# A change to a kernel

A Trainium2 kernel in raw Bass. Each change is traced through the code before it is run; then its result is given, and at the end why.

## The inputs

The reference program's inputs, by name, type and shape:

~~~text
x: float32 [3125, 256]
src: int32 [53125]
dst: int32 [53125]
edge_attr_96: float32 [53125, 96]
edge_weight1: float32 [53125, 1]
L0_gnn_W_msg: float32 [512, 256]
L0_gnn_b_msg: float32 [256]
L0_gnn_W_upd: float32 [512, 256]
L0_gnn_b_upd: float32 [256]
L0_gnn_gamma: float32 [256]
L0_gnn_beta: float32 [256]
L1_gnn_u: float32 [8, 64]
L1_gnn_W1: float32 [608, 1024]
L1_gnn_b1: float32 [1024]
L1_gnn_W2: float32 [1024, 256]
L1_gnn_b2: float32 [256]
L2_gnn_Wc: float32 [256, 240]
L2_gnn_Wp: float32 [64, 16]
L2_gnn_attn_src: float32 [1, 4, 64]
L2_gnn_attn_dst: float32 [1, 4, 64]
L2_gnn_pos_attn_src: float32 [1, 4, 16]
L2_gnn_pos_attn_dst: float32 [1, 4, 16]
L2_gnn_att_comb: float32 [4, 2]
L3_gnn_W_pool: float32 [256, 256]
L3_gnn_b_pool: float32 [256]
L3_gnn_W_self: float32 [256, 256]
L3_gnn_b_self: float32 [256]
L3_gnn_W_neigh: float32 [256, 256]
L3_gnn_b_neigh: float32 [256]
~~~

## The kernel

This version passes the check below. Parts that the changes do not touch are left out, as marked.

~~~python
from contextlib import ExitStack
import concourse.bass as bass
from concourse import mybir
F32 = mybir.dt.float32
BF16 = mybir.dt.bfloat16
I32 = mybir.dt.int32
ALU = mybir.AluOpType
ACT = mybir.ActivationFunctionType
P = 128
N = 3125
E = 53125
D = 256
NT = 125
NB = N // NT
WN = N + P
TG = 4
GE = TG * P
SLOTS = 4
T = -(-E // (GE * SLOTS)) * TG * SLOTS
# ... lines 20 to 28 left out
H = 4
# ... lines 30 to 40 left out
def freed(i, s, buffers):
    return i * SLOTS + (s + 1 + CREDIT - buffers)
def tiles_before(i, s, t):
    return i * (SLOTS * TG) + (s * TG + t + CREDIT)
def hold(eng, sem, value, least=1):
    value = value if isinstance(value, int) else eng.to_reg(value)
    eng.wait_ge(sem, least)
    eng.wait_ge(sem, value)
def pipelined(eng, stages):
    for g in range(-max(ahead for _, ahead in stages), 0):
        for stage, ahead in stages:
            if g + ahead >= 0:
                stage(0, g + ahead)
    with eng.Fori(0, NI - 1) as i:
        for s in range(SLOTS):
            for stage, ahead in stages:
                k = s + ahead
                stage(i + 1 if k >= SLOTS else i, k % SLOTS)
    for s in range(SLOTS):
        for stage, ahead in stages:
            if s + ahead < SLOTS:
                stage(NI - 1, s + ahead)
class Kernel:
    def __init__(self, nc, ctx, a, out):
        self.nc, self.ctx, self.a, self.out = nc, ctx, a, out
        self.before = {}
# ... lines 67 to 75 left out
    def ps(self, name, shape, ctx):
        size = 1
        for n in shape[1:]:
            size *= n
        banks = ctx.enter_context(self.nc.psum_tensor(name, [shape[0], -(-size // BANK) * BANK], F32))
        flat = banks[:, 0:size]
        if len(shape) == 3:
            return flat.rearrange("p (a b) -> p a b", a=shape[1])
        if len(shape) == 4:
            return flat.rearrange("p (a b c) -> p a b c", a=shape[1], b=shape[2])
        return flat
# ... lines 87 to 97 left out
    def prepare(self):
# ... lines 99 to 111 left out
        self.ones = sb("ones", [P, P])
# ... lines 113 to 117 left out
        with ExitStack() as ctx:
# ... lines 119 to 152 left out
            with nc.Block() as block:
# ... lines 154 to 160 left out
                def _(dve):
# ... lines 162 to 173 left out
                    nc.vector.memset(self.ones[:], 1.0)
# ... lines 175 to 187 left out
                    link(nc.vector.scalar_tensor_tensor(out=rel_end[:], in0=rel[:], scalar=1.0, in1=flag[:],
                                                        op0=ALU.add, op1=ALU.mult))
                    link(nc.vector.tensor_scalar(rel_end[:], rel_end[:], -1.0, None, ALU.add))
# ... lines 191 to 193 left out
                    link(nc.vector.tensor_scalar(other[:], flag[:], -FLT, FLT, ALU.mult, ALU.add))
                    link(nc.vector.scalar_tensor_tensor(out=mask[:], in0=flag[:], scalar=-FLT, in1=other[:],
                                                        op0=ALU.mult, op1=ALU.add))
# ... lines 197 to 202 left out
                def _(t):
                    t.wait_ge(chain, lines_made)
                    for k, rows in enumerate((src_f, rel, rel_end, w_rows)):
                        for q in range(RQ):
                            last = nc.tensor.transpose(psT[k][:, q * RT:(q + 1) * RT], rows[:, q, :],
# ... lines 208 to 218 left out
    def normalize(self, name):
        nc = self.nc
        chain, root, rstd, made = (self.sem(f"{name}_{k}") for k in ("stats", "root", "rstd", "h"))
        turned, kept = self.sem(f"{name}_turned"), self.sem(f"{name}_kept")
        with ExitStack() as ctx:
            st = self.sb(f"{name}_st", [NT, NB, 6], ctx=ctx)
            mv = self.sb(f"{name}_mv", [NT, NB, 2], ctx=ctx)
            sd = self.sb(f"{name}_sd", [NT, NB], ctx=ctx)
            rs = self.sb(f"{name}_rs", [NT, NB], ctx=ctx)
            nm = self.sb(f"{name}_nm", [NT, NB], ctx=ctx)
            ps = [self.ps(f"{name}_ps{k}", [P, 2, P], ctx) for k in range(2)]
            with nc.Block() as block:
                @block.vector
                def _(dve):
                    for b in range(NB):
                        nc.vector.bn_stats(st[:, b, :], self.x[:, b, :]).then_inc(chain, 1)
                    for b in range(NB):
                        dve.wait_ge(chain, b + 1)
                        nc.vector.bn_aggr(mv[:, b, :], st[:, b, :]).then_inc(chain, 1)
                    dve.wait_ge(chain, 2 * NB)
                    nc.vector.tensor_scalar(sd[:], mv[:, :, 1], EPS, None, ALU.add).then_inc(chain, 1)
                    dve.wait_ge(root, 1)
                    nc.vector.reciprocal(rs[:], sd[:]).then_inc(chain, 1)
                    dve.wait_ge(chain, 2 * NB + 2)
                    nc.vector.scalar_tensor_tensor(out=nm[:], in0=mv[:, :, 0], scalar=-1.0, in1=rs[:],
                                                   op0=ALU.mult, op1=ALU.mult).then_inc(rstd, 1)
                    for b in range(NB):
                        dve.wait_ge(turned, b + 1)
                        nc.vector.tensor_copy(self.hT[:, :, b * NT:(b + 1) * NT], ps[b % 2][:, :, 0:NT]).then_inc(kept, 1)
                @block.scalar
                def _(act):
                    act.wait_ge(chain, 2 * NB + 1)
                    nc.scalar.activation(sd[:], sd[:], ACT.Sqrt).then_inc(root, 1)
                    act.wait_ge(rstd, 1)
                    for b in range(NB):
                        nc.scalar.activation(self.h[:, b, :], self.x[:, b, :], ACT.Relu, scale=rs[:, b:b + 1],
                                             bias=nm[:, b:b + 1]).then_inc(made, 1)
                @block.tensor
                def _(t):
                    for b in range(NB):
                        t.wait_ge(made, b + 1)
                        if b >= 2:
                            t.wait_ge(kept, b - 1)
                        for k in range(2):
                            last = nc.tensor.transpose(ps[b % 2][:, k, 0:NT], self.h[:, b, k * P:(k + 1) * P],
                                                       self.ident[0:NT, 0:NT])
                        last.then_inc(turned, 1)
    def clear(self, name, tile):
        with self.nc.Block() as block:
            @block.gpsimd
            def _(pool):
                self.nc.gpsimd.memset(tile[:], 0.0)
    def start_events(self, engine, events):
        for event in events:
            engine.sem_inc(event, CREDIT)
    def sum_pass(self, name, table, width, window_table, window_width, attention):
        nc = self.nc
        ev = {k: self.sem(f"{name}_{k}") for k in (
            "one_hots", "expanded", "added", "weighed", "summed", "tile_added", "logit", "exps")}
        with ExitStack() as ctx:
            index = self.sb(f"{name}_index", [P, SLOTS, TG], I32, ctx)
            rows = self.sb(f"{name}_rows", [P, SLOTS, TG, width], ctx=ctx)
            line = self.sb(f"{name}_line", [P, SLOTS, GE], BF16, ctx)
            window = self.sb(f"{name}_window", [P, SLOTS, TG, window_width], ctx=ctx)
            by_node = self.sb(f"{name}_by_node", [P, SLOTS, GE], ctx=ctx)
# ... lines 284 to 297 stand in the diff
                        sp.dma_start(line[:, s, :], self.place_line[bass.ds(i * (SLOTS * GE) + s * GE, GE)]
                                     .partition_broadcast(P)).then_inc(self.line_in[s], 16)
                        hold(sp, ev["expanded"], freed(i, s, SLOTS))
                        for t, base in enumerate(self.bases(mybir.EngineType.SP, i, s)):
                            sp.dma_start(window[:, s, t, :], window_table[bass.ds(base, P), :]
                                         ).then_inc(self.window_in[s], 16)
                    pipelined(sp, [(fetch, 0)])
                @block.gpsimd
# ... lines 306 to 311 stand in the diff
                                bass.IndirectOffsetOnAxis(ap=index[:, s, t:t + 1], axis=0)
                            ).then_inc(self.rows_in[s], 16)
                    pipelined(pool, [(gather, 0)])
                @block.vector
                def _(dve):
                    self.start_events(dve, [ev["one_hots"], ev["added"], ev["logit"], ev["tile_added"]])
                    def one_hots(i, s):
                        dve.wait_ge(ev["summed"], freed(i, s, SLOTS))
                        dve.wait_ge(*self.landed(self.line_in, i, s))
                        nc.vector.tensor_scalar(by_node[:, s, :], line[:, s, :], self.partition[:, 0:1], None,
                                                ALU.is_equal)
                        place = self.place[:, bass.ds(i * (SLOTS * TG) + s * TG, TG)]
                        nc.vector.tensor_tensor(by_edge[:, s, :, :],
                                                self.columns[:].unsqueeze(1).to_broadcast([P, TG, P]),
                                                place.unsqueeze(2).to_broadcast([P, TG, P]),
                                                ALU.is_equal).then_inc(ev["one_hots"], 1)
# ... lines 328 to 334 stand in the diff
                        dve.wait_ge(*self.landed(self.rows_in, i, s, TG))
# ... lines 336 to 349 stand in the diff
                        b = s % 2
                        for t in range(TG):
                            last = nc.vector.tensor_tensor(
                                rows[:, s, t, 0:D].rearrange("p (h d) -> p h d", h=H),
                                rows[:, s, t, 0:D].rearrange("p (h d) -> p h d", h=H),
                                exps[:, b, t, :].unsqueeze(2).to_broadcast([P, H, HD]), ALU.mult)
                        last.then_inc(ev["weighed"], 1)
                    def accumulate(i, s):
                        bases = self.bases(mybir.EngineType.DVE, i, s)
                        dve.wait_ge(ev["summed"], ready(i, s))
                        for t, base in enumerate(bases):
# ... lines 361 to 374 stand in the diff
                        act.wait_ge(ev["added"], ready(i, s))
                        nc.scalar.activation(rows[:, s, :, :], rows[:, s, :, :], ACT.Relu).then_inc(ev["weighed"], 1)
                    def exp(i, s):
                        act.wait_ge(ev["added"], ready(i, s))
                        act.wait_ge(ev["summed"], freed(i, s, 2))
                        nc.scalar.activation(exps[:, s % 2, :, :], logit[:, s % 2, :, :],
                                             ACT.Exp).then_inc(ev["exps"], 1)
                    self.start_events(act, [ev["exps"]] if attention else [ev["weighed"]])
                    pipelined(act, [(exp if attention else relu, 0)])
                @block.tensor
                def _(pe):
                    self.start_events(pe, [ev["expanded"], ev["summed"]])
# ... lines 387 to 409 stand in the diff
        self.pass_over(self.window_in, TG)
    def max_pass(self, name, blocks, outT, table=None, weighted=False, sums=None):
        nc = self.nc
        nk, width = len(blocks), sum(blocks)
        bw = blocks[0]
        ev = {k: self.sem(f"{name}_{k}") for k in (
            "weighed", "turned", "scanned", "back", "kept", "ends", "placed", "stored", "tile_added")}
        with ExitStack() as ctx:
            index = self.sb(f"{name}_index", [P, SLOTS, TG], I32, ctx)
            rows = self.sb(f"{name}_rows", [P, SLOTS, TG, width], ctx=ctx)
            line = self.sb(f"{name}_line", [P, SLOTS, GE], BF16, ctx)
            scan = self.sb(f"{name}_scan", [bw, 2, nk, GE], ctx=ctx)
# ... lines 422 to 431 stand in the diff
                    def mask(i, s):
                        hold(sp, ev["scanned"], freed(i, s, SLOTS))
                        sp.dma_start(line[:, s, :], self.mask_line[bass.ds(i * (SLOTS * GE) + s * GE, GE)]
                                     .partition_broadcast(P)).then_inc(self.line_in[s], 16)
                    def fetch_index(i, s):
                        hold(sp, ev["turned"], freed(i, s, SLOTS))
                        sp.dma_start(index[:, s, :], self.source[:, bass.ds(i * (SLOTS * TG) + s * TG, TG)]
                                     ).then_inc(self.index_in[s], 16)
                        mask(i, s)
                    def fetch_attributes(i, s):
                        hold(sp, ev["placed"], freed(i, s, SLOTS))
                        if isinstance(i, int) and i == NI - 1 and s == SLOTS - 1:
                            left = FULL - (NG - 1) * TG
                            src = self.a["edge_attr_96"]
                            sp.dma_start(rows[:, s, 0:left, :], src[(FULL - left) * P:FULL * P, :].rearrange(
                                "(t p) f -> p t f", p=P)).then_inc(self.index_in[s], 16)
                            sp.dma_start(rows[0:REST, s, left, :], src[FULL * P:E, :]).then_inc(self.index_in[s], 16)
                        else:
                            sp.dma_start(rows[:, s, :, :], self.a["edge_attr_96"][
                                bass.ds(i * (SLOTS * GE) + s * GE, GE), :].rearrange("(t p) f -> p t f", p=P)
                            ).then_inc(self.index_in[s], 16)
                        mask(i, s)
                    pipelined(sp, [(fetch_index if table is not None else fetch_attributes, 0)])
                if table is not None:
                    @block.gpsimd
                    def _(pool):
                        def gather(i, s):
                            hold(pool, *self.landed(self.index_in, i, s), least=16)
                            for t in range(TG):
                                nc.gpsimd.indirect_dma_start(
                                    rows[:, s, t, :], None, table,
                                    bass.IndirectOffsetOnAxis(ap=index[:, s, t:t + 1], axis=0)
                                ).then_inc(self.rows_in[s], 16)
                        pipelined(pool, [(gather, 0)])
                def rows_landed(eng, i, s):
                    if table is not None:
                        eng.wait_ge(*self.landed(self.rows_in, i, s, TG))
                    else:
                        sem, value = self.landed(self.index_in, i, s)
                        last = isinstance(i, int) and i == NI - 1 and s == SLOTS - 1
                        eng.wait_ge(sem, value + 16 if last else value)
                @block.scalar
                def _(act):
                    self.start_events(act, [ev["kept"], ev["stored"]] + ([ev["weighed"]] if weighted else []))
                    def weigh(i, s):
                        rows_landed(act, i, s)
                        for t in range(TG):
                            w = self.weight[:, bass.ds(i * (SLOTS * TG) + (s * TG + t), 1)]
                            last = nc.scalar.activation(rows[:, s, t, :], rows[:, s, t, :], ACT.Copy, scale=w)
                        last.then_inc(ev["weighed"], 1)
                    def keep(i, s):
                        act.wait_ge(ev["back"], ready(i, s))
                        act.wait_ge(ev["placed"], freed(i, s, SLOTS))
                        nc.scalar.copy(by_edge[:, s, :, :], ps_back[:]).then_inc(ev["kept"], 1)
                    def store(i, s):
                        bases = self.bases(mybir.EngineType.Activation, i, s)
                        act.wait_ge(ev["placed"], ready(i, s))
                        for t, base in enumerate(bases):
# ... lines 490 to 496 stand in the diff
                    def run_scan(i, s):
                        dve.wait_ge(ev["placed"], freed(i, s, SLOTS))
                        place = self.place_end[:, bass.ds(i * (SLOTS * TG) + s * TG, TG)]
                        first_hots = nc.vector.tensor_tensor(
                            ends[:, s, :, :], self.columns[:].unsqueeze(1).to_broadcast([P, TG, P]),
                            place.unsqueeze(2).to_broadcast([P, TG, P]), ALU.is_equal)
                        if sums is not None:
                            place = self.place[:, bass.ds(i * (SLOTS * TG) + s * TG, TG)]
                            first_hots = nc.vector.tensor_tensor(
                                every[:, s, :, :], self.columns[:].unsqueeze(1).to_broadcast([P, TG, P]),
                                place.unsqueeze(2).to_broadcast([P, TG, P]), ALU.is_equal)
                        first_hots.then_inc(ev["ends"], 1)
                        dve.wait_ge(*self.landed(self.line_in, i, s))
                        dve.wait_ge(ev["turned"], ready(i, s))
                        dve.wait_ge(ev["back"], freed(i, s, 2))
# ... lines 512 to 518 stand in the diff
                        bases = self.bases(mybir.EngineType.DVE, i, s)
                        dve.wait_ge(ev["placed"], ready(i, s))
# ... lines 521 to 529 stand in the diff
                    def turn(i, s):
                        if weighted:
# ... lines 532 to 541 stand in the diff
                        hold(pe, ev["scanned"], ready(i, s))
                        hold(pe, ev["kept"], freed(i, s, 1))
                        for t in range(TG):
                            for k in range(nk):
                                last = nc.tensor.transpose(ps_back[:, t, k * bw:(k + 1) * bw],
                                                           scan[:, s % 2, k, t * P:(t + 1) * P],
                                                           self.ident[0:bw, 0:bw])
                        last.then_inc(ev["back"], 1)
                    def put(i, s):
                        pe.wait_ge(ev["kept"], ready(i, s))
# ... lines 552 to 569 stand in the diff
            self.pass_over(self.rows_in, TG)
        else:
            self.pass_over(self.index_in, 1, more=(SLOTS - 1,))
    def row(self, vector, parts=NT):
        return vector.partition_broadcast(parts)
    def message_tables(self):
        nc, a = self.nc, self.a
        self.source_table = nc.dram_tensor("message_source_table", [N, D], F32).ap()
        self.window_table = nc.dram_tensor("message_window_table", [WN, D], F32).ap()
        loads, made, copied, biased, stores, clear = (self.sem(f"msg_{k}") for k in (
            "loads", "made", "copied", "biased", "stores", "clear"))
        with ExitStack() as ctx:
            w = self.sb("msg_w", [P, 2, 2 * D], ctx=ctx)
# ... lines 583 to 590 stand in the diff
                    for half in range(2):
                        sp.dma_start(w[:, :, half * D:(half + 1) * D],
                                     a["L0_gnn_W_msg"][half * D:(half + 1) * D, :].rearrange("(k p) n -> p k n", p=P)
                                     ).then_inc(loads, 16)
                    sp.dma_start(bias[:], self.row(a["L0_gnn_b_msg"])).then_inc(loads, 16)
                    sp.wait_ge(clear, 1)
                    sp.dma_start(self.window_table[N:WN, :], zero[:]).then_inc(stores, 16)
                    for b in range(NB):
                        sp.wait_ge(copied, b + 1)
                        sp.dma_start(self.source_table[b * NT:(b + 1) * NT, :], out[:, b, 0:D]).then_inc(stores, 16)
                        sp.wait_ge(biased, b + 1)
                        sp.dma_start(self.window_table[b * NT:(b + 1) * NT, :], out[:, b, D:2 * D]).then_inc(stores, 16)
                    sp.wait_ge(stores, 16 * (2 * NB + 1))
                @block.gpsimd
                def _(pool):
                    nc.gpsimd.memset(zero[:], 0.0).then_inc(clear, 1)
                    nc.gpsimd.memset(self.aggT[:], 0.0)
                @block.tensor
                def _(pe):
                    pe.wait_ge(loads, 48)
                    for b in range(NB):
                        if b >= 2:
                            pe.wait_ge(copied, b - 1)
                            pe.wait_ge(biased, b - 1)
                        for half, ps in enumerate((ps_source, ps_window)):
                            for k in range(2):
                                last = nc.tensor.matmul(ps[b % 2][:], self.hT[:, k, b * NT:(b + 1) * NT],
                                                        w[:, k, half * D:(half + 1) * D], start=k == 0, stop=k == 1)
                        last.then_inc(made, 1)
                @block.scalar
                def _(act):
                    for b in range(NB):
                        act.wait_ge(made, b + 1)
                        nc.scalar.copy(out[:, b, 0:D], ps_source[b % 2][:]).then_inc(copied, 1)
                @block.vector
                def _(dve):
                    dve.wait_ge(loads, 48)
                    for b in range(NB):
                        dve.wait_ge(made, b + 1)
                        nc.vector.tensor_tensor(out[:, b, D:2 * D], ps_window[b % 2][:], bias[:],
                                                ALU.add).then_inc(biased, 1)
    def message_update(self):
        nc, a = self.nc, self.a
        loads, made, added, relued, chain, root, scaled = (self.sem(f"upd_{k}") for k in (
            "loads", "made", "added", "relued", "chain", "root", "scaled"))
        u = self.h
        with ExitStack() as ctx:
            w = self.sb("upd_w", [P, 4, D], ctx=ctx)
            bias, gamma, beta = (self.sb(f"upd_{k}", [NT, D], ctx=ctx) for k in ("bias", "gamma", "beta"))
            st = self.sb("upd_st", [NT, NB, 6], ctx=ctx)
            mv = self.sb("upd_mv", [NT, NB, 2], ctx=ctx)
            sd, rs, nm = (self.sb(f"upd_{k}", [NT, NB], ctx=ctx) for k in ("sd", "rs", "nm"))
            ps = [self.ps(f"upd_ps{k}", [NT, D], ctx) for k in range(2)]
            with nc.Block() as block:
                @block.sync
                def _(sp):
                    sp.dma_start(w[:], a["L0_gnn_W_upd"].rearrange("(k p) n -> p k n", p=P)).then_inc(loads, 16)
                    for t, k in ((bias, "b_upd"), (gamma, "gamma"), (beta, "beta")):
                        sp.dma_start(t[:], self.row(a[f"L0_gnn_{k}"])).then_inc(loads, 16)
                @block.tensor
                def _(pe):
                    pe.wait_ge(loads, 64)
                    for b in range(NB):
                        if b >= 2:
                            pe.wait_ge(added, b - 1)
# ... lines 656 to 661 left out
                def _(act):
                    for b in range(NB):
                        act.wait_ge(added, b + 1)
# ... lines 665 to 672 left out
                def _(dve):
                    dve.wait_ge(loads, 64)
                    for b in range(NB + 1):
                        if b < NB:
                            dve.wait_ge(made, b + 1)
                            nc.vector.tensor_tensor(u[:, b, :], ps[b % 2][:], bias[:], ALU.add).then_inc(added, 1)
# ... lines 679 to 685 left out
                    nc.vector.tensor_scalar(sd[:], mv[:, :, 1], EPS, None, ALU.add).then_inc(chain, 1)
# ... lines 687 to 691 left out
                    nc.vector.tensor_tensor(self.x[:], self.x[:], beta[:].unsqueeze(1).to_broadcast([NT, NB, D]),
                                            ALU.add).then_inc(chain, 1)
                    for b in range(NB):
                        dve.wait_ge(scaled, b + 1)
                        nc.vector.tensor_tensor(u[:, b, :], u[:, b, :], gamma[:], ALU.mult).then_inc(chain, 1)
                        if b > 0:
                            dve.wait_ge(chain, 2 * NB + 4 + b)
                            nc.vector.tensor_tensor(self.x[:, b - 1, :], self.x[:, b - 1, :], u[:, b - 1, :], ALU.add)
                    dve.wait_ge(chain, 3 * NB + 4)
                    nc.vector.tensor_tensor(self.x[:, NB - 1, :], self.x[:, NB - 1, :], u[:, NB - 1, :], ALU.add)
    def mlp(self, maxT, sums):
        nc, a = self.nc, self.a
        loads, chain, means, graph, b1_made, hidden, relued, outer, added, based = (self.sem(f"mlp_{k}") for k in (
            "loads", "chain", "means", "graph", "b1_made", "hidden", "relued", "outer", "added", "based"))
        HB = HID // P
        with ExitStack() as ctx:
# ... lines 708 to 717 left out
            with nc.Block() as block:
# ... lines 719 to 729 left out
                def _(pool):
                    nc.gpsimd.tensor_tensor(self.x[:], self.x[:], self.h[:], ALU.add).then_inc(based, 1)
                    pool.wait_ge(loads, 160)
                    pool.wait_ge(based, 1)
                    nc.gpsimd.tensor_tensor(self.x[:], self.x[:], b2[:].unsqueeze(1).to_broadcast([NT, NB, D]),
                                            ALU.add).then_inc(based, 1)
                @block.vector
                def _(dve):
                    cnt = sums[:, 1, 0:N]
# ... lines 739 to 742 left out
                    nc.vector.tensor_tensor(cnt, cnt, sums[:, 0, 0:N], ALU.mult).then_inc(means, 1)
                    dve.wait_ge(graph, 1)
                    nc.vector.tensor_tensor(b1[:], b1[:], ps_g[:], ALU.add).then_inc(b1_made, 1)
                    dve.wait_ge(based, 2)
                    for b in range(NB):
                        dve.wait_ge(outer, b + 1)
                        nc.vector.tensor_tensor(self.x[:, b, :], self.x[:, b, :], ps_o[b % 2][:], ALU.add
                                                ).then_inc(added, 1)
# ... lines 751 to 763 left out
                def _(pe):
# ... lines 765 to 771 left out
                    for c0, cn in CHUNKS:
                        moving = [self.hT[:, 0, c0:c0 + cn], self.hT[:, 1, c0:c0 + cn], sums[:, 0, c0:c0 + cn],
                                  maxT[:, 0, c0:c0 + cn], sums[:, 1, c0:c0 + cn]]
# ... lines 775 to 783 left out
                        for t in range(cn // NT):
                            if b >= 2:
                                pe.wait_ge(added, b - 1)
# ... lines 787 to 791 left out
    def attention_tables(self):
        nc, a = self.nc, self.a
        AW = D + H
        folds_made = 0
        self.attention_table = nc.dram_tensor("att_table", [N, AW], F32).ap()
        self.head_table = nc.dram_tensor("att_heads", [N, H], F32).ap()
# ... lines 798 to 800 left out
        with ExitStack() as ctx:
# ... lines 802 to 805 left out
            comb = self.sb("att_comb", [P, H, 2], ctx=ctx)
            own = self.sb("att_own", [P, 2, H], ctx=ctx)
            own_b = self.sb("att_own_b", [P, 2, H], ctx=ctx)
            own_p = self.sb("att_own_p", [U, H], ctx=ctx)
            own_pb = self.sb("att_own_pb", [U, H], ctx=ctx)
            fold = self.sb("att_fold", [P, 2, 2, H], ctx=ctx)
            fold_p = self.sb("att_fold_p", [U, 2, H], ctx=ctx)
            w = self.sb("att_w", [P, 2, D + 2 * H], ctx=ctx)
            out = self.sb("att_out", [NT, NB, AW], ctx=ctx)
            ps_t = self.ps("att_ps_t", [P, 2, 2, P], ctx)
            ps_v = self.ps("att_ps_v", [P, 2, 2 * H], ctx)
            ps = [self.ps(f"att_ps{k}", [NT, D + 2 * H], ctx) for k in range(2)]
            ps_d = [self.ps(f"att_ps_d{k}", [H, 512], ctx) for k in range(2)]
            with nc.Block() as block:
# ... lines 820 to 836 left out
                def _(pool):
                    nc.gpsimd.memset(wc[:], 0.0).then_inc(clears, 1)
                    nc.gpsimd.memset(wp[:], 0.0).then_inc(clears, 1)
                    nc.gpsimd.iota(own[:], pattern=[[P, 2], [-HD, H]], base=0, channel_multiplier=1,
                                   allow_small_or_imprecise_dtypes=True).then_inc(marks, 1)
                    nc.gpsimd.iota(own_p[:], pattern=[[-POS, H]], base=0, channel_multiplier=1,
# ... lines 843 to 846 left out
                def _(dve):
# ... lines 848 to 872 left out
                    nc.vector.tensor_copy(w[:, :, D:D + 2 * H], ps_v[:]).then_inc(rhs, 1)
# ... lines 874 to 877 left out
                def _(pe):
# ... lines 879 to 899 left out
                    for c, (c0, cn) in enumerate(CHUNKS):
                        if c >= 2:
                            pe.wait_ge(dkept, c - 1)
                        for k in range(2):
                            last = nc.tensor.matmul(ps_d[c % 2][:, 0:cn], w[:, k, D + H:D + 2 * H],
# ... lines 905 to 911 left out
    def logit_table(self, largestT):
        nc = self.nc
        self.logit_rows = nc.dram_tensor("logit_window_table", [WN, 2 * H], F32).ap()
        chain, made, kept, clear, stores = (self.sem(f"log_{k}") for k in ("chain", "made", "kept", "clear", "stores"))
        with ExitStack() as ctx:
            out = self.sb("log_out", [NT, NB, 2 * H], ctx=ctx)
            zero = self.sb("log_zero", [P, 2 * H], ctx=ctx)
            ps = self.ps("log_ps", [NT, NB, 2 * H], ctx)
            with nc.Block() as block:
# ... lines 921 to 924 left out
                def _(dve):
                    m, d = largestT[:, 0, 0:N], self.dstT[:, 0:N]
                    nc.vector.tensor_tensor(m, m, d, ALU.add).then_inc(chain, 1)
# ... lines 928 to 933 left out
                def _(pe):
                    pe.wait_ge(chain, 2)
                    for b in range(NB):
                        nodes = slice(b * NT, (b + 1) * NT)
                        nc.tensor.transpose(ps[:, b, 0:H], self.dstT[:, nodes], self.ident[0:H, 0:H])
                        last = nc.tensor.transpose(ps[:, b, H:2 * H], largestT[:, 0, nodes], self.ident[0:H, 0:H])
# ... lines 940 to 947 left out
    def attention_update(self):
        nc = self.nc
        marks, chain, spread, inverted, divided, turned, added, based = (self.sem(f"fin_{k}") for k in (
            "marks", "chain", "spread", "inverted", "divided", "turned", "added", "based"))
        with ExitStack() as ctx:
            own = self.sb("fin_own", [H, D], ctx=ctx)
            less = self.sb("fin_less", [H, D], ctx=ctx)
# ... lines 955 to 957 left out
            with nc.Block() as block:
                @block.gpsimd
                def _(pool):
                    nc.gpsimd.iota(own[:], pattern=[[1, D]], base=0, channel_multiplier=-HD,
                                   allow_small_or_imprecise_dtypes=True).then_inc(marks, 1)
                    nc.gpsimd.tensor_tensor(self.x[:], self.x[:], self.h[:], ALU.add).then_inc(based, 1)
                @block.vector
                def _(dve):
                    den = self.denomT[:, 0:N]
                    nc.vector.tensor_scalar(den, den, 1e-30, None, ALU.max).then_inc(chain, 1)
# ... lines 968 to 974 left out
                    for c0, cn in CHUNKS:
                        for k in range(2):
# ... lines 977 to 979 left out
                            at = self.aggT[:, k, c0:c0 + cn]
                            nc.vector.tensor_tensor(at, at, inv[:, n % 2, 0:cn], ALU.mult).then_inc(divided, 1)
                            n += 1
                    dve.wait_ge(based, 1)
                    for b in range(NB):
                        dve.wait_ge(turned, b + 1)
                        nc.vector.tensor_tensor(self.x[:, b, :], self.x[:, b, :], ps[b % 2][:], ALU.add
                                                ).then_inc(added, 1)
                @block.tensor
                def _(pe):
# ... lines 990 to 999 left out
                    for b in range(NB):
                        if b >= 2:
                            pe.wait_ge(added, b - 1)
# ... lines 1003 to 1006 left out
    def pool_table(self):
        nc, a = self.nc, self.a
        loads, turned, kept, made, added, relued, stores = (self.sem(f"pool_{k}") for k in (
            "loads", "turned", "kept", "made", "added", "relued", "stores"))
        names = ("pool", "self", "neigh")
        self.wT = {k: self.sb(f"w_{k}T", [P, 2, D]) for k in names}
        with ExitStack() as ctx:
# ... lines 1014 to 1018 left out
            with nc.Block() as block:
# ... lines 1020 to 1030 left out
                def _(pe):
# ... lines 1032 to 1039 left out
                    for b in range(NB):
                        if b >= 2:
                            pe.wait_ge(added, b - 1)
# ... lines 1043 to 1047 left out
                def _(dve):
# ... lines 1049 to 1053 left out
                    for b in range(NB):
                        dve.wait_ge(made, b + 1)
                        nc.vector.tensor_tensor(out[:, b, :], ps[b % 2][:], bias[:], ALU.add).then_inc(added, 1)
                @block.scalar
                def _(act):
                    for b in range(NB):
                        act.wait_ge(added, b + 1)
                        nc.scalar.activation(out[:, b, :], out[:, b, :], ACT.Relu).then_inc(relued, 1)
    def pool_update(self):
        nc, a = self.nc, self.a
        loads, made, biased, added, stores = (self.sem(f"out_{k}") for k in (
            "loads", "made", "biased", "added", "stores"))
        with ExitStack() as ctx:
            b_self, b_neigh = (self.sb(f"out_{k}", [NT, D], ctx=ctx) for k in ("b_self", "b_neigh"))
            ps = [self.ps(f"out_ps{k}", [NT, D], ctx) for k in range(2)]
            with nc.Block() as block:
                @block.sync
                def _(sp):
                    sp.dma_start(b_self[:], self.row(a["L3_gnn_b_self"])).then_inc(loads, 16)
                    sp.dma_start(b_neigh[:], self.row(a["L3_gnn_b_neigh"])).then_inc(loads, 16)
                    for b in range(NB):
                        sp.wait_ge(added, b + 1)
# ... lines 1076 to 1078 left out
                def _(pool):
                    pool.wait_ge(loads, 32)
                    for k, bias in enumerate((b_self, b_neigh)):
                        if k:
                            pool.wait_ge(biased, k)
                        nc.gpsimd.tensor_tensor(self.x[:], self.x[:], bias[:].unsqueeze(1).to_broadcast([NT, NB, D]),
                                                ALU.add).then_inc(biased, 1)
                @block.tensor
                def _(pe):
                    for b in range(NB):
                        if b >= 2:
                            pe.wait_ge(added, b - 1)
# ... lines 1091 to 1096 left out
                def _(dve):
                    dve.wait_ge(biased, 2)
                    for b in range(NB):
                        dve.wait_ge(made, b + 1)
                        nc.vector.tensor_tensor(self.x[:, b, :], self.x[:, b, :], ps[b % 2][:], ALU.add
                                                ).then_inc(added, 1)
def build(nc, a, out):
    with ExitStack() as ctx:
# ... lines 1105 to 1108 left out
        k.sum_pass("msg", k.source_table, D, k.window_table, D, attention=False)
        k.message_update()
        k.normalize("norm1")
        with ExitStack() as layer:
            maxT = k.sb("maxT", [AF, 1, WN], ctx=layer)
            sums = k.sb("sums", [AF, 2, WN], ctx=layer)
            k.clear("attr_clear", sums)
            k.max_pass("attr", [AF], maxT, sums=sums)
            k.mlp(maxT, sums)
        k.normalize("norm2")
        with ExitStack() as layer:
            k.dstT = k.sb("dstT", [H, N], ctx=layer)
            k.denomT = k.sb("denomT", [H, WN], ctx=layer)
            largestT = k.sb("largestT", [H, 1, WN], ctx=layer)
            k.attention_tables()
            k.max_pass("logit", [H], largestT, table=k.head_table)
            k.logit_table(largestT)
            k.sum_pass("att", k.attention_table, D + H, k.logit_rows, 2 * H, attention=True)
# ... lines 1127 to 1129 left out
        k.max_pass("pool_max", [P, P], k.aggT, table=k.source_table, weighted=True)
# ... lines 1131 to 1152 left out
~~~

## The check

Each version is built for the chip and then run in the instruction-level simulator with its race detector on. The run must end, and the outputs must be finite and agree with the reference within bounds. A version can fail by a data race, a semaphore race, a deadlock, NaN or inf, wrong values, a read of memory that it has not written, or a refusal by the build. The simulator fills memory that was never written with NaN and refuses most reads of bytes that still belong to an earlier tile.

## Change 1, to the kernel above

~~~diff
--- before.py
+++ after.py
@@ -284,14 +284,14 @@
             by_edge = self.sb(f"{name}_by_edge", [P, SLOTS, TG, P], ctx=ctx)
             logit = self.sb(f"{name}_logit", [P, 2, TG, H], ctx=ctx)
             exps = self.sb(f"{name}_exps", [P, 2, TG, H], ctx=ctx)
-            ps_window = self.ps(f"{name}_ps_window", [P, TG, window_width], ctx)
-            ps_sum = self.ps(f"{name}_ps_sum", [P, TG, 2, P], ctx)
-            ps_den = self.ps(f"{name}_ps_den", [P, TG, P], ctx)
+            ps_window = [self.ps(f"{name}_ps_window{b}", [P, TG, window_width], ctx) for b in range(2)]
+            ps_sum = [self.ps(f"{name}_ps_sum{b}", [P, TG, 2, P], ctx) for b in range(2)]
+            ps_den = [self.ps(f"{name}_ps_den{b}", [P, TG, P], ctx) for b in range(2)] if attention else None
             with nc.Block() as block:
                 @block.sync
                 def _(sp):
                     def fetch(i, s):
-                        hold(sp, ev["summed"], freed(i, s, SLOTS))
+                        hold(sp, ev["added"], freed(i, s, SLOTS))
                         sp.dma_start(index[:, s, :], self.source[:, bass.ds(i * (SLOTS * TG) + s * TG, TG)]
                                      ).then_inc(self.index_in[s], 16)
                         hold(sp, ev["one_hots"], freed(i, s, SLOTS))
@@ -306,6 +306,7 @@
                 def _(pool):
                     def gather(i, s):
                         hold(pool, *self.landed(self.index_in, i, s), least=16)
+                        hold(pool, ev["summed"], freed(i, s, SLOTS))
                         for t in range(TG):
                             nc.gpsimd.indirect_dma_start(
                                 rows[:, s, t, :], None, table,
@@ -328,7 +329,7 @@
                     def add(i, s):
                         dve.wait_ge(ev["expanded"], ready(i, s))
                         dve.wait_ge(*self.landed(self.rows_in, i, s, TG))
-                        nc.vector.tensor_tensor(rows[:, s, :, :], ps_window[:], rows[:, s, :, :],
+                        nc.vector.tensor_tensor(rows[:, s, :, :], ps_window[s % 2][:], rows[:, s, :, :],
                                                 ALU.add).then_inc(ev["added"], 1)
                     def make_logit(i, s):
                         dve.wait_ge(ev["expanded"], ready(i, s))
@@ -336,14 +337,14 @@
                         b = s % 2
                         step = lambda k: (i * (2 * SLOTS) + (2 * s + k + CREDIT))
                         dve.wait_ge(ev["weighed"], freed(i, s, 2))
-                        nc.vector.tensor_tensor(logit[:, b, :, :], rows[:, s, :, D:D + H], ps_window[:, :, 0:H],
+                        nc.vector.tensor_tensor(logit[:, b, :, :], rows[:, s, :, D:D + H], ps_window[b][:, :, 0:H],
                                                 ALU.add).then_inc(ev["logit"], 1)
                         dve.wait_ge(ev["logit"], step(1))
                         nc.vector.scalar_tensor_tensor(out=logit[:, b, :, :], in0=logit[:, b, :, :], scalar=0.2,
                                                        in1=logit[:, b, :, :], op0=ALU.mult,
                                                        op1=ALU.max).then_inc(ev["logit"], 1)
                         dve.wait_ge(ev["logit"], step(2))
-                        nc.vector.tensor_tensor(logit[:, b, :, :], logit[:, b, :, :], ps_window[:, :, H:2 * H],
+                        nc.vector.tensor_tensor(logit[:, b, :, :], logit[:, b, :, :], ps_window[b][:, :, H:2 * H],
                                                 ALU.subtract).then_inc(ev["added"], 1)
                     def weigh(i, s):
                         dve.wait_ge(ev["exps"], ready(i, s))
@@ -361,14 +362,14 @@
                             dve.wait_ge(ev["tile_added"], tiles_before(i, s, t))
                             if attention:
                                 den = self.denomT[:, bass.ds(base, P)]
-                                nc.vector.tensor_tensor(den, den, ps_den[0:H, t, :], ALU.add)
+                                nc.vector.tensor_tensor(den, den, ps_den[s % 2][0:H, t, :], ALU.add)
                             at = self.aggT[:, :, bass.ds(base, P)]
-                            nc.vector.tensor_tensor(at, at, ps_sum[:, t, :, :], ALU.add).then_inc(ev["tile_added"], 1)
+                            nc.vector.tensor_tensor(at, at, ps_sum[s % 2][:, t, :, :], ALU.add).then_inc(ev["tile_added"], 1)
                     if attention:
                         self.start_events(dve, [ev["weighed"]])
-                        pipelined(dve, [(one_hots, 3), (make_logit, 2), (weigh, 1), (accumulate, 0)])
+                        pipelined(dve, [(accumulate, 0), (one_hots, 4), (make_logit, 3), (weigh, 2)])
                     else:
-                        pipelined(dve, [(one_hots, 3), (add, 1), (accumulate, 0)])
+                        pipelined(dve, [(accumulate, 0), (one_hots, 4), (add, 2)])
                 @block.scalar
                 def _(act):
                     def relu(i, s):
@@ -387,23 +388,23 @@
                     def expand(i, s):
                         pe.wait_ge(ev["one_hots"], ready(i, s))
                         pe.wait_ge(*self.landed(self.window_in, i, s, TG))
-                        pe.wait_ge(ev["added"], freed(i, s, 1))
+                        pe.wait_ge(ev["added"], freed(i, s, 2))
                         for t in range(TG):
-                            last = nc.tensor.matmul(ps_window[:, t, :], by_node[:, s, t * P:(t + 1) * P],
+                            last = nc.tensor.matmul(ps_window[s % 2][:, t, :], by_node[:, s, t * P:(t + 1) * P],
                                                     window[:, s, t, :], start=True, stop=True)
                         last.then_inc(ev["expanded"], 1)
                     def gather_sums(i, s):
                         pe.wait_ge(ev["weighed"], ready(i, s))
-                        pe.wait_ge(ev["tile_added"], tiles_before(i, s, 0))
+                        pe.wait_ge(ev["tile_added"], tiles_before(i, s, 1 - TG))
                         for t in range(TG):
                             if attention:
-                                nc.tensor.matmul(ps_den[0:H, t, :], exps[:, s % 2, t, :], by_edge[:, s, t, :],
+                                nc.tensor.matmul(ps_den[s % 2][0:H, t, :], exps[:, s % 2, t, :], by_edge[:, s, t, :],
                                                  start=True, stop=True)
                             for k in range(2):
-                                last = nc.tensor.matmul(ps_sum[:, t, k, :], rows[:, s, t, k * P:(k + 1) * P],
+                                last = nc.tensor.matmul(ps_sum[s % 2][:, t, k, :], rows[:, s, t, k * P:(k + 1) * P],
                                                         by_edge[:, s, t, :], start=True, stop=True)
                         last.then_inc(ev["summed"], 1)
-                    pipelined(pe, [(expand, 2), (gather_sums, 0)])
+                    pipelined(pe, [(gather_sums, 1), (expand, 3)])
         self.pass_over(self.index_in)
         self.pass_over(self.line_in)
         self.pass_over(self.rows_in, TG)
@@ -422,10 +423,11 @@
             by_edge = self.sb(f"{name}_by_edge", [P, SLOTS, TG, width], ctx=ctx)
             ends = self.sb(f"{name}_ends", [P, SLOTS, TG, P], ctx=ctx)
             every = self.sb(f"{name}_every", [P, SLOTS, TG, P], ctx=ctx) if sums is not None else None
-            ps_turned = [self.ps(f"{name}_ps_turned{k}", [bw, GE], ctx) for k in range(nk)]
+            ps_turned = [[self.ps(f"{name}_ps_turned{b}{k}", [bw, GE], ctx) for k in range(nk)] for b in range(2)]
             ps_back = self.ps(f"{name}_ps_back", [P, TG, width], ctx)
             ps_placed = self.ps(f"{name}_ps_placed", [bw, TG, nk, P], ctx)
-            ps_sums = self.ps(f"{name}_ps_sums", [bw, TG, 2, P], ctx) if sums is not None else None
+            ps_sums = [self.ps(f"{name}_ps_sums{b}", [bw, TG, 2, P], ctx) if sums is not None else None
+                       for b in range(2)]
             with nc.Block() as block:
                 @block.sync
                 def _(sp):
@@ -490,7 +492,7 @@
                             act.wait_ge(ev["stored"], tiles_before(i, s, t))
                             nc.scalar.copy(outT[:, :, bass.ds(base, P)], ps_placed[:, t, :, :]
                                            ).then_inc(ev["stored"], 1)
-                    pipelined(act, ([(weigh, 3)] if weighted else []) + [(keep, 1), (store, 0)])
+                    pipelined(act, ([(weigh, 3)] if weighted else []) + [(store, 0), (keep, 1)])
                 @block.vector
                 def _(dve):
                     self.start_events(dve, [ev["ends"]] + ([ev["tile_added"]] if sums is not None else []))
@@ -512,7 +514,7 @@
                         dve.wait_ge(ev["scanned"], freed(i, s, 1))
                         for k in range(nk):
                             last = nc.vector.tensor_tensor_scan(
-                                scan[:, s % 2, k, :], line[0:bw, s, :], ps_turned[k][:],
+                                scan[:, s % 2, k, :], line[0:bw, s, :], ps_turned[s % 2][k][:],
                                 scan[:, 1 - s % 2, k, GE - 1:GE], ALU.min, ALU.max)
                         last.then_inc(ev["scanned"], 1)
                     def accumulate(i, s):
@@ -521,9 +523,9 @@
                         for t, base in enumerate(bases):
                             dve.wait_ge(ev["tile_added"], tiles_before(i, s, t))
                             at = sums[:, :, bass.ds(base, P)]
-                            nc.vector.tensor_tensor(at, at, ps_sums[:, t, :, :], ALU.add).then_inc(ev["tile_added"], 1)
+                            nc.vector.tensor_tensor(at, at, ps_sums[s % 2][:, t, :, :], ALU.add).then_inc(ev["tile_added"], 1)
                     nc.vector.memset(scan[:, 1, :, GE - 1:GE], 0.0).then_inc(ev["scanned"], CREDIT)
-                    pipelined(dve, [(run_scan, 1)] + ([(accumulate, 0)] if sums is not None else []))
+                    pipelined(dve, [(run_scan, 2)] + ([(accumulate, 0)] if sums is not None else []))
                 @block.tensor
                 def _(pe):
                     self.start_events(pe, [ev["turned"], ev["back"], ev["placed"]])
@@ -532,10 +534,10 @@
                             pe.wait_ge(ev["weighed"], ready(i, s))
                         else:
                             rows_landed(pe, i, s)
-                        pe.wait_ge(ev["scanned"], freed(i, s, 1))
+                        pe.wait_ge(ev["scanned"], freed(i, s, 2))
                         for k in range(nk):
                             for t in range(TG):
-                                last = nc.tensor.transpose(ps_turned[k][:, t * P:(t + 1) * P],
+                                last = nc.tensor.transpose(ps_turned[s % 2][k][:, t * P:(t + 1) * P],
                                                            rows[:, s, t, k * bw:(k + 1) * bw], self.ident[:])
                         last.then_inc(ev["turned"], 1)
                     def turn_back(i, s):
@@ -552,18 +554,18 @@
                         pe.wait_ge(ev["ends"], ready(i, s))
                         pe.wait_ge(ev["stored"], tiles_before(i, s, 0))
                         if sums is not None:
-                            pe.wait_ge(ev["tile_added"], tiles_before(i, s, 0))
+                            pe.wait_ge(ev["tile_added"], tiles_before(i, s, 1 - TG))
                         for t in range(TG):
                             if sums is not None:
-                                nc.tensor.matmul(ps_sums[:, t, 0, :], rows[:, s, t, :], every[:, s, t, :],
+                                nc.tensor.matmul(ps_sums[s % 2][:, t, 0, :], rows[:, s, t, :], every[:, s, t, :],
                                                  start=True, stop=True)
-                                nc.tensor.matmul(ps_sums[:, t, 1, :], self.ones[:, 0:bw], every[:, s, t, :],
+                                nc.tensor.matmul(ps_sums[s % 2][:, t, 1, :], self.ones[:, 0:bw], every[:, s, t, :],
                                                  start=True, stop=True)
                             for k in range(nk):
                                 last = nc.tensor.matmul(ps_placed[:, t, k, :], by_edge[:, s, t, k * bw:(k + 1) * bw],
                                                         ends[:, s, t, :], start=True, stop=True)
                         last.then_inc(ev["placed"], 1)
-                    pipelined(pe, [(turn, 2), (turn_back, 1), (put, 0)])
+                    pipelined(pe, [(put, 0), (turn_back, 1), (turn, 2)])
         self.pass_over(self.line_in)
         if table is not None:
             self.pass_over(self.index_in)
@@ -583,8 +585,8 @@
             bias = self.sb("msg_bias", [NT, D], ctx=ctx)
             out = self.sb("msg_out", [NT, NB, 2 * D], ctx=ctx)
             zero = self.sb("msg_zero", [P, D], ctx=ctx)
-            ps_source = [self.ps(f"msg_ps_source{k}", [NT, D], ctx) for k in range(2)]
-            ps_window = [self.ps(f"msg_ps_window{k}", [NT, D], ctx) for k in range(2)]
+            ps_source = [self.ps(f"msg_table_ps_s{k}", [NT, D], ctx) for k in range(2)]
+            ps_window = [self.ps(f"msg_table_ps_w{k}", [NT, D], ctx) for k in range(2)]
             with nc.Block() as block:
                 @block.sync
                 def _(sp):
~~~

### Trace

1. Hunks in order.
 - PSUM in `sum_pass`: `ps_window`, `ps_sum` and `ps_den` become pairs, and `ps_den` exists only for attention.
 - SP `fetch`: the index hold moves from `summed` to `added`. Pool `gather`: gains a hold on `summed`.
 - DVE: `add`, `make_logit` and `accumulate` index `s % 2`; the order becomes accumulate 0, one_hots 4, then make_logit 3 and weigh 2, or add 2.
 - PE: `expand` waits `freed(i, s, 2)`, `gather_sums` waits `tiles_before(i, s, 1 - TG)`; the order is gather_sums 1, expand 3.
 - `max_pass`: `ps_turned` and `ps_sums` become pairs; ACT runs store before keep; DVE run_scan goes 2 ahead; `turn` waits scanned with 2 buffers; `put` waits the shorter tile count; PE runs put, turn_back, turn.
 - `message_tables`: PSUM names change.

2. PSUM space, 512 fp32 per bank, 8 banks.
 - msg: window 4*256 = 1024, 2 banks, twice = 4; sum 4*2*128 = 1024, twice = 4; total 8.
 - att: window 4*8 = 32, 1 bank, twice = 2; sum 4; den 512, twice = 2; total 8.
 - attr, with 96 columns as the name `edge_attr_96` suggests: turned 2, back 384 = 1, placed 1, sums 4; total 8.
 - pool_max: turned 2*2 = 4, back 2, placed 2; total 8. logit: turned 2, back 1, placed 1.
 The 8 banks of the Trainium skill's PSUM page are filled exactly. The printed tensors are scoped by `ctx`; no printed line keeps PSUM across passes.

3. Names. `msg_ps_window0` would now be made by both `message_tables` and `sum_pass("msg")`. The rename to `msg_table_ps_w{k}` removes that. `ps_turned{b}{k}` gives 00, 01, 10, 11, all distinct.

4. Does `pipelined` support an offset of 4? At s = 0, k = 4 gives (i+1, 0); at s = 3, k = 7 gives (i+1, 3). The prologue runs g = -4..-1, giving `one_hots` 0..3. The epilogue has `s + 4 < 4` never true, and the last loop trip i = NI-2 already made groups of NI-1. Every group runs once.

5. Index slot. Number groups g = 4i+s, so `freed` with n buffers asks for group g-n done. `fetch(g+4)` writes the index after `added(g)`. Both `add` and `make_logit` wait `landed(self.rows_in, i, s, TG)` before incrementing `added`, so all four gathers of g have landed and have read their index. The pool has also passed its `index_in` wait for g, so the next +16 cannot satisfy the old one.

6. Rows slot. Removing `summed` from SP would leave `gather(g+4)` free to overwrite rows still read by `gather_sums(g)`. The added `hold(pool, ev["summed"], freed(i, s, SLOTS))` stands before the indirect DMAs. `summed(g)` follows `weighed(g)`, which follows ReLU or the DVE multiply. The overwrite is ordered, and so are the `rows_in` increments against the DVE wait for g.

7. Line and window slots keep their holds on `one_hots` and `expanded`. `one_hots(g+4)` writes `by_node` and `by_edge` after `summed(g)`; `expand(g)` was issued earlier on PE than `gather_sums(g)`, and the PE page says matmuls complete in program order.

8. `ps_window` pair: `expand(g+2)` waits `added(g)`, the last read by DVE (the third logit op in attention, after its `logit` waits). Separate banks serve g and g+1, so no collision.

9. `ps_sum` and `ps_den`: is `1 - TG` enough? `gather_sums(g)` waits CREDIT + 4g - 3 = CREDIT + 4(g-1) + 1: all four tiles of g-2 and the first of g-1. The buffer was last read by accumulate(g-2). The `den` add of tile 3 carries no increment, but a later increment on the DVE queue, from g-1's first tile, is required, and that tile itself waited for g-2's last. Group 0 asks CREDIT-3, the same value as `freed(0, 0, 4)`; CREDIT's line is left out.

10. Does that extra tile deadlock? PE step g: gather_sums(g+1), expand(g+3). DVE step g starts with accumulate(g), which needs `summed(g)` from PE step g-1. Its first tile releases gather_sums(g+1).
 - Attention, DVE step g: one_hots(g+4) needs `summed(g)` and a line whose fetch needs added, one_hots and expanded of g. make_logit(g+3) needs expand(g+3) from PE step g and weighed(g+1) from DVE step g-1. expand(g+3) needs one_hots(g+3) from step g-1 and added(g+1) from step g-2. weigh(g+2) needs exp(g+2), which needs added(g+2) and `summed(g)`. All lie behind.
 - Non-attention: add(g+2) needs expand(g+2) from PE step g-1; gather_sums(g+1) needs added(g+1) from DVE step g-1.

11. Prologue by hand, attention. DVE: oh0; oh1, logit0; oh2, logit1, weigh0; oh3, logit2, weigh1. PE: expand0; expand1; gather_sums0, expand2. logit2 waits expand2, behind gather_sums0, which needs weigh0, already issued before logit2. expand2 needs added(0). The last PE trip is gather_sums of the final group after accumulate's first tile of the one before; SLOTS-1 = 3 is reached by s = 2, ahead 1. It closes.

12. `exps` and `logit` stay double: exp(g+2) waits `summed(g)`; make_logit(g+2) waits `weighed(g)`, which followed exp(g)'s read.

13. `max_pass` buffers. turn(g+2) waits scanned(g), the reader of `ps_turned[g % 2]`. run_scan(g+2) waits back(g) for `scan`, scanned(g+1) for the carry, and placed(g-2) for `ends` and `every`. The first scan reads the column memset to 0.0, after `scanned` reaches CREDIT. turn_back(g+1) waits kept(g) on the single `ps_back`. put(g) waits every store of g-1 on the single `ps_placed`, and step 9's count covers `ps_sums`.

14. `max_pass` cycle test. PE step g: put(g) needs kept(g) and stored(g-1) from ACT step g-1, ends(g) from DVE step g-2, and accumulate(g-1)'s first tile, behind run_scan(g+1) at DVE step g-1. That scan needs turn(g+1) from PE step g-1. turn_back(g+1) needs that scan. turn(g+2) needs weigh(g+2) from ACT step g-1, or rows whose fetch needs placed(g-2) in attr, or in logit rows whose index fetch needs turned(g-2). ACT store(g) then keep(g+1) match put(g), turn_back(g+1) in PE's order. Start: turn0; turn_back0, turn1; put0 after keep0. No ring appears.

15. When `sums` is None, `ps_sums` is `[None, None]` and is only indexed under `sums is not None`. `ps_den` is likewise touched only under `attention`. Operand kinds are unchanged; Pool gains only a semaphore wait.

16. Weighing: the riskiest new access is the earlier index fetch with the rows gather, closed by the `rows_in` wait before `added` and by the new `summed` hold on the pool. The next is the exact fill of 8 banks, which fits. No fault stands, so the forecast is a pass.

Verdict before the run: it passes the check (chance of passing: 89 in 100).

### Result

The version passed the check.

## Why change 1 passed

A near version deadlocked:

~~~text
DeadlockException: Deadlock detected!
simulate(): machine quiescent with 40 timeline(s) still parked — deadlock:
  Core 0: PE waits for DVE, DVE waits for PE.
  The program has branches, so an instruction said to be still to come may never run.
  Core 0: PE is stuck at I-7790 (Matmult, kernel.py:401): att_tile_added (Sem211) is 4 and must be >= 5. 
~~~

From that version to this one:

~~~diff
--- before.py
+++ after.py
@@ -368,7 +368,7 @@
                     if attention:
                         self.start_events(dve, [ev["weighed"]])
-                        pipelined(dve, [(one_hots, 4), (make_logit, 3), (weigh, 2), (accumulate, 0)])
+                        pipelined(dve, [(accumulate, 0), (one_hots, 4), (make_logit, 3), (weigh, 2)])
                     else:
-                        pipelined(dve, [(one_hots, 4), (add, 2), (accumulate, 0)])
+                        pipelined(dve, [(accumulate, 0), (one_hots, 4), (add, 2)])
                 @block.scalar
                 def _(act):
~~~

The easiest place to break was the slot wait order between DVE and PE in attention. PE runs `[(gather_sums, 1), (expand, 3)]`. In step g, `gather_sums(g+1)` waits `tiles_before(i, s, 1 - TG)`, which includes the first tile of `accumulate(g)`, and `expand(g+3)` is queued behind it. On DVE, `make_logit(g+3)` waits `ev["expanded"]` for that same expand.

The line that keeps it right is `pipelined(dve, [(accumulate, 0), (one_hots, 4), (make_logit, 3), (weigh, 2)])`. `accumulate(g)` needs from PE only `summed(g)`, which PE issued one step earlier. It therefore adds its first tile before DVE blocks on `make_logit(g+3)`.

The near version put `(accumulate, 0)` last. DVE then waited at `make_logit(g+3)` for an expand queued behind `gather_sums(g+1)`, and that one waited for `accumulate(g)`, further down DVE's own queue. The message fits: PE and DVE wait on each other, and `att_tile_added` is 4 and must be >= 5, one tile short. It names PE's wait but not DVE's instruction; that DVE sat in `make_logit` is likely.

The message names the attention pass. In msg, `add(g+2)` needs `expand(g+2)`, which PE issued a step earlier, so the old order closes no ring there. The rule comes from the code: each engine's stages block in the order listed.

The trace in hindsight. The forecast was right. Step 10 decided it: "Its first tile releases gather_sums(g+1)", with `expand(g+3)` placed behind it and `make_logit(g+3)` waiting on that expand. The near version's deadlock is that same ring with accumulate listed last. Step 11 checked the prologue correctly, and step 9's count of CREDIT + 4g - 3 agrees with a wait one tile above the four-tile boundary. Step 16 picked another access as the riskiest and did not return to the DVE order. CREDIT, NI and `ready` stand on left-out lines. The pass settles the exact fill of 8 PSUM banks for the build, and the absence of a ring in the simulated run; a run on the chip is not run.

To carry over. When a pipelined stage on one engine is made to wait for the first tile of another engine's stage, check that the stage supplying that tile is listed ahead of any stage that, in the same step, waits for work queued behind the waiter; a stage whose awaited work was issued a step earlier closes no ring there.
